# A change to a kernel

A Trainium2 kernel in raw Bass. Each change is traced through the code before it is run; then its result is given, and at the end why.

## The inputs

From the reference program:

~~~python
kernel_name = 'mk_gnn_preln_d1_gnn_r32_e89b06'
~~~

The reference program's inputs, by name, type and shape:

~~~text
x: float32 [3125, 128]
src: int32 [103125]
dst: int32 [103125]
edge_attr_64: float32 [103125, 64]
L0_gnn_Wf1: float32 [320, 128]
L0_gnn_bf1: float32 [128]
L0_gnn_Ws1: float32 [320, 128]
L0_gnn_bs1: float32 [128]
L0_gnn_gamma1: float32 [128]
L0_gnn_beta1: float32 [128]
L0_gnn_rmean1: float32 [128]
L0_gnn_rvar1: float32 [128]
L0_gnn_Wf2: float32 [320, 128]
L0_gnn_bf2: float32 [128]
L0_gnn_Ws2: float32 [320, 128]
L0_gnn_bs2: float32 [128]
L0_gnn_gamma2: float32 [128]
L0_gnn_beta2: float32 [128]
L0_gnn_rmean2: float32 [128]
L0_gnn_rvar2: float32 [128]
~~~

## The kernel

This version passes the check below. Parts that the changes do not touch are left out, as marked.

~~~python
from contextlib import ExitStack
import concourse.bass as bass
from concourse import mybir
F32 = mybir.dt.float32
I32 = mybir.dt.int32
ALU = mybir.AluOpType
ACT = mybir.ActivationFunctionType
AX_X = mybir.AxisListType.X
P = 128
WINDOW = 64
GROUP = 8
QUAD = 4
QUADS = GROUP // QUAD
UNIT = 5
BANK = 512
EPS = 1e-5
LAYERS = 2
def edge_groups(edges):
    return -(-edges // (P * GROUP))
def padded_nodes(nodes):
    return -(-(nodes + WINDOW + 1) // (P * UNIT)) * P * UNIT
def cgconv_kernel(nc, nodes, edges, x_rows, x_cols, src_cols, dst_cols, dst_row, edge_feats, w_src, w_dst,
                  w_edge, bias, params, out):
    F = x_rows.shape[1]
    FE = edge_feats.shape[0]
    C = 2 * F
    NODES = x_rows.shape[0]
    BLOCKS = NODES // P
    UNITS = BLOCKS // UNIT
    UCOLS = UNIT * P
    GROUPS = dst_cols.shape[1] // GROUP
    TILES = GROUPS * GROUP
    QN = GROUPS * QUADS
    GE = GROUP * P
    QC = QUAD * C
    CHUNKS = [(c, min(BANK, NODES - c)) for c in range(0, NODES, BANK)]
    NCH = len(CHUNKS)
    assert F == P and FE + WINDOW == P and GROUPS > 3
    source_table = [nc.dram_tensor(f"source_table{l}", (NODES, C), F32).ap() for l in range(LAYERS)]
    target_table = [nc.dram_tensor(f"target_table{l}", (NODES, C), F32).ap() for l in range(LAYERS)]
    with ExitStack() as ctx:
        def sb(name, shape, dt=F32):
            return ctx.enter_context(nc.sbuf_tensor(name, shape, dt))
        def sem(name):
            return ctx.enter_context(nc.semaphore(name))
        rows = sb("rows", [P, BLOCKS, F])
        xT = sb("xT", [P, NODES])
        hT = sb("hT", [P, NODES])
        sums = sb("sums", [P, NODES])
        counts = sb("counts", [P, NODES])
        inverse = sb("inverse", [P, NODES])
        update = sb("update", [P, 2, UCOLS])
        stats = sb("stats", [P, BLOCKS, 6])
        moments = sb("moments", [P, BLOCKS, 2])
        deviation = sb("deviation", [P, BLOCKS])
        rstd = sb("rstd", [P, BLOCKS])
        wsrc = sb("wsrc", [P, LAYERS, C])
        wdst = sb("wdst", [P, LAYERS, C])
# ... lines 59 to 65 left out
        ident = sb("ident", [P, P])
        ones = sb("ones", [P, P])
# ... lines 68 to 70 left out
        dst_i = sb("dst_i", [P, TILES], I32)
# ... lines 72 to 81 left out
        src_i = sb("src_i", [P, 2, GROUP], I32)
        gathered = sb("gathered", [P, 4, QC])
        z = sb("z", [P, 4, QC])
        soft = sb("soft", [P, 4, QC])
        message = sb("message", [P, 4, QUAD * F])
        onehot = sb("onehot", [P, 2, GROUP * WINDOW])
        clipped = sb("clipped", [P, 2, WINDOW])
        slot_i = sb("slot_i", [P, 2], I32)
        all_onehot = rows[:, :, :].rearrange("p b f -> p (b f)")
        ps = ctx.enter_context(nc.psum_tensor("ps", [P, 8 * BANK], F32))
        Z_AT = [0, QC]
        SUM_AT = [4 * BANK, 5 * BANK]
        CNT_AT = [6 * BANK, 7 * BANK]
        UNIT_AT = [0, 3 * BANK]
        x_landed = [sem(f"x_landed{u}") for u in range(UNITS)]
        xT_landed = sem("xT_landed")
        targets_landed = sem("targets_landed")
        source_weights_landed = sem("source_weights_landed")
        weights_landed = sem("weights_landed")
        params_landed = sem("params_landed")
        filled = sem("filled")
        constants_ready = sem("constants_ready")
# ... lines 104 to 130 left out
        z_added = sem("z_added")
        act_step = sem("act_step")
        logs_ready = sem("logs_ready")
        soft_ready = sem("soft_ready")
        gates_ready = sem("gates_ready")
        messages_ready = sem("messages_ready")
        onehot_ready = sem("onehot_ready")
        quads_summed = sem("quads_summed")
        sums_added = sem("sums_added")
        counted = sem("counted")
        inverted = sem("inverted")
        g_loaded = sem("g_loaded")
        g_open = sem("g_open")
        g_rows = sem("g_rows")
        g_z = sem("g_z")
        g_dve = sem("g_dve")
        g_act = sem("g_act")
        g_chunk = sem("g_chunk")
        g_added = sem("g_added")
        inverse_step = sem("inverse_step")
        update_half = sem("update_half")
        nodes_updated = sem("nodes_updated")
# ... lines 153 to 155 left out
        PLAN = [("t", 0, 0)]
# ... lines 157 to 161 left out
        def takes(eng_kind, item):
            return sum((k == "d") == (eng_kind == "dve") for k, *_ in PLAN[:PLAN.index(item) + 1])
        USES = [-(-GROUPS // 2), GROUPS // 2]
        def landings(layer, q, i):
            return i + (layer * USES[q] + 1)
        LAST_GROUP = GROUPS - 1
        SPARE = TILES - -(-edges // P)
        LAST_SLOT = 2 * (LAST_GROUP % 2) + 1
        assert SPARE < QUAD and (GROUPS < 4 or GROUPS % 2)
        def rows_value(layer, q, h, i):
            value = landings(layer, q, i) * 16 * QUAD
            if 2 * q + h == LAST_SLOT:
                last = isinstance(i, int) and 2 * i + q == LAST_GROUP
                value = value - 16 * SPARE * (layer + last)
            return value
        def table_unit(table, u):
            return table[u * UCOLS:(u + 1) * UCOLS, :].rearrange("(k p) c -> p k c", p=P)
        def wait_taken(eng, item):
            kind = "dve" if item[0] == "d" else "act"
            eng.wait_ge(dve_took if kind == "dve" else act_took, takes(kind, item))
        def stage_total(layer, s):
            return 16 * (layer + 1) * len(range(s, UNITS, 2))
        def stage(table, u):
            ring = gathered if table == 0 else z
            flat = ring[:, :, :].rearrange("p s c -> p (s c)")
            at = (u % 2) * UNIT * C
            return flat[:, at:at + UNIT * C].rearrange("p (k c) -> p k c", c=C)
        def stage_wait(eng, layer, table, u):
            before = layer * len(range(u % 2, UNITS, 2)) + u // 2
            if before:
                eng.wait_ge(stage_stored[table][u % 2], 16 * before)
        def run_groups(eng, step, ahead):
            peel = 2 + ahead // 2 * 2
            last = peel + (GROUPS - 1 - peel) // 2 * 2
            for g in range(peel):
                step(g, g % 2, g // 2)
            with eng.Fori(peel // 2, last // 2) as i:
                step(2 * i, 0, i)
                step(2 * i + 1, 1, i)
            for g in range(last, GROUPS + ahead):
                step(g, g % 2, g // 2)
        def is_sorted(eng):
            eng.wait_ge(flag_ready, 1)
            return eng.value_load(sorted_flag[0:1, 0:1], min_val=0, max_val=1)
        @block.sync
        def _(sp):
            for u in range(UNITS):
                sp.dma_start(rows[:, u * UNIT:(u + 1) * UNIT, :],
                             x_rows[u * UCOLS:(u + 1) * UCOLS, :].rearrange("(k p) f -> p k f", p=P))\
                    .then_inc(x_landed[u], 16)
            sp.dma_start(dst_i[:, :], dst_cols).then_inc(targets_landed, 16)
            sp.dma_start(wdst[:, :, :], w_dst.rearrange("l p c -> p l c")).then_inc(weights_landed, 16)
            for s in range(2):
                sp.dma_start(right[WINDOW:P, :, s, :], w_edge.rearrange("l p c -> p l c"))\
                    .then_inc(weights_landed, 16)
            sp.dma_start(biasb[:, :, :], bias.rearrange("l c -> (l c)").rearrange("(a l c) -> a l c", a=1, l=LAYERS)
                         .broadcast_to([P, LAYERS, C])).then_inc(weights_landed, 16)
            def store_table(layer, table, dram):
                for u in range(UNITS):
                    wait_taken(sp, ("sd"[table], layer, u))
                    sp.dma_start(table_unit(dram, u), stage(table, u)).then_inc(stage_stored[table][u % 2], 16)
            def load_edges(layer, g, q, i):
                if isinstance(g, int) and g < 2:
                    if layer:
                        sp.wait_ge(z_ready, layer * QN)
                        for s in range(4):
                            sp.wait_ge(rows_landed[s], rows_value(layer - 1, s // 2, s % 2, USES[s // 2] - 1))
# ... lines 229 to 241 left out
            def load_window(layer, g, q):
                first = sp.value_load(dst_i[0:1, bass.ds(g * GROUP, 1)], min_val=0, max_val=nodes - 1)
                sp.dma_start(right[0:WINDOW, layer, q, :], target_table[layer][bass.ds(first, WINDOW), :])\
                    .then_inc(window_landed[q], 16)
            def group_loads(layer):
                def step(g, q, i):
                    if not (isinstance(g, int) and g < 2):
                        load_edges(layer, g, q, i)
                    load_window(layer, g, q)
                return step
            def target_stored(layer):
                store_table(layer, 1, target_table[layer])
                for s in range(2):
                    sp.wait_ge(stage_stored[1][s], stage_total(layer, s))
            def general_loads(layer):
                with sp.Fori(0, TILES) as t:
                    T = t + layer * TILES
                    sp.wait_ge(g_added, T * NCH + 1)
                    sp.sem_inc(loads_open, 1)
                    sp.dma_start(slot_i[:, 0:1], src_cols[:, bass.ds(t, 1)],
                                 allow_slow_non_contiguous=True).then_inc(g_loaded, 16)
                    sp.dma_start(slot_i[:, 1:2], dst_cols[:, bass.ds(t, 1)],
                                 allow_slow_non_contiguous=True).then_inc(g_loaded, 16)
                    sp.dma_start(left[WINDOW:P, 0, 0:P], edge_feats[:, bass.ds(t * P, P)])\
                        .then_inc(g_loaded, 16)
# ... lines 267 to 294 left out
        def _(pool):
            nc.gpsimd.memset(eps[:, :], EPS).then_inc(constants_ready, 1)
            nc.gpsimd.memset(ones[:, :], 1.0).then_inc(constants_ready, 1)
            nc.gpsimd.memset(ident[:, :], 0.0).then_inc(filled, 1)
            pool.wait_ge(filled, 1)
            nc.gpsimd.affine_select(out=ident[:, :], in_=ident[:, :], compare_op=ALU.not_equal, fill=1.0,
                                    base=0, pattern=[[-1, P]], channel_multiplier=1)\
                .then_inc(constants_ready, 1)
            nc.gpsimd.iota(part_id[:, :], [[0, 1]], base=0, channel_multiplier=1,
                           allow_small_or_imprecise_dtypes=True).then_inc(constants_ready, 1)
            nc.gpsimd.iota(node_ids[:, :], [[1, NODES]], base=0, channel_multiplier=0,
                           allow_small_or_imprecise_dtypes=True).then_inc(constants_ready, 1)
            nc.gpsimd.memset(counts[:, :], 0.0).then_inc(constants_ready, 1)
            nc.gpsimd.memset(inverse[:, :], 1.0).then_inc(constants_ready, 1)
            nc.gpsimd.memset(sums[:, :], 0.0).then_inc(g_added, 1)
            def gathers(layer):
                def step(g, q, i):
                    pool.wait_ge(src_landed[q], 16 * landings(layer, q, i))
                    for h in range(QUADS):
                        n = g * QUADS + h + layer * QN
                        slot = 2 * q + h
                        if not (isinstance(n, int) and n < 4):
                            pool.wait_ge(z_added, n - 3)
                        pool.sem_inc(gather_open, 1)
                        last = isinstance(g, int) and g == LAST_GROUP and h == QUADS - 1
                        for k in range(QUAD - SPARE * last):
                            t = h * QUAD + k
                            pool.indirect_dma_start(
                                out=gathered[:, slot, k * C:(k + 1) * C], out_offset=None,
                                in_=source_table[layer],
                                in_offset=bass.IndirectOffsetOnAxis(ap=src_i[:, q, t:t + 1], axis=0))\
                                .then_inc(rows_landed[slot], 16)
                return step
            def general_gathers(layer):
                with pool.Fori(0, TILES) as t:
                    T = t + layer * TILES
                    pool.wait_ge(g_loaded, (T + 1) * 48)
                    pool.sem_inc(g_open, 1)
                    for k, table in enumerate((source_table, target_table)):
                        pool.indirect_dma_start(
                            out=gathered[:, 0, k * C:(k + 1) * C], out_offset=None, in_=table[layer],
                            in_offset=bass.IndirectOffsetOnAxis(ap=slot_i[:, k:k + 1], axis=0))\
                            .then_inc(g_rows, 16)
            flag = None
            for layer in range(LAYERS):
                if layer:
                    pool.wait_ge(update_half, layer * UNITS)
                    nc.gpsimd.memset(sums[:, :], 0.0).then_inc(cleared, 1)
                for s in range(2):
                    pool.wait_ge(stage_stored[0][s], stage_total(layer, s))
                if flag is None:
                    flag = is_sorted(pool)
                with pool.If(flag == 1):
                    run_groups(pool, gathers(layer), 0)
                with pool.Else():
                    general_gathers(layer)
        @block.scalar
        def _(act):
            act.dma_start(par[:, :, :], params).then_inc(params_landed, 16)
            act.dma_start(wsrc[:, :, :], w_src.rearrange("l p c -> p l c")).then_inc(source_weights_landed, 16)
            act.wait_ge(params_landed, 16)
            act.wait_ge(constants_ready, 1)
            nc.scalar.activation(spread[:, :], par[:, :, 3], ACT.Sqrt, bias=eps[:, 0:1]).then_inc(spread_done, 1)
            def take_rows(u):
                act.wait_ge(unit_made, PLAN.index(("t", 0, u)) + 1)
                at = UNIT_AT[PLAN.index(("t", 0, u)) % 2]
                nc.scalar.activation(hT[:, u * UCOLS:(u + 1) * UCOLS], ps[:, at:at + UCOLS], ACT.Relu)\
                    .then_inc(act_took, 1)
            for u in range(UNITS):
                act.wait_ge(moments_ready, (u + 1) * UNIT)
                blocks = slice(u * UNIT, (u + 1) * UNIT)
                nc.scalar.activation(deviation[:, blocks], moments[:, blocks, 1], ACT.Sqrt, bias=eps[:, 0:1])\
                    .then_inc(deviation_ready, 1)
            nc.scalar.preload_act_table_set("natural_log_exp_and_others")
            def take_source(layer, u):
                i = PLAN.index(("s", layer, u))
                act.wait_ge(unit_made, i + 1)
                stage_wait(act, layer, 0, u)
                at = UNIT_AT[i % 2]
                nc.scalar.activation(stage(0, u), ps[:, at:at + UNIT * C].rearrange("p (k c) -> p k c", c=C),
                                     ACT.Copy).then_inc(act_took, 1)
            def softplus_gates(layer):
                def gate(n, s):
                    act.wait_ge(soft_ready, n + 1)
                    half = soft[:, s, :].rearrange("p (t c) -> p t c", c=C)[:, :, 0:F]
                    nc.scalar.activation(half, half, ACT.Exp, scale=-1.0).then_inc(gates_ready, 1)
                def step(g, q, i):
                    for h in range(QUADS):
                        n = g * QUADS + h + layer * QN
                        s = 2 * q + h
                        if not (isinstance(g, int) and g >= GROUPS):
                            act.wait_ge(z_added, n + 1)
                            if not (isinstance(n, int) and n < 4):
                                act.wait_ge(messages_ready, n - 3)
                            nc.scalar.activation(soft[:, s, :], z[:, s, :], ACT.Abs).then_inc(act_step, 1)
                            act.wait_ge(act_step, 2 * n + 1)
                            nc.scalar.activation(soft[:, s, :], soft[:, s, :], ACT.Exp, scale=-1.0)\
                                .then_inc(act_step, 1)
                            act.wait_ge(act_step, 2 * n + 2)
                            nc.scalar.activation(soft[:, s, :], soft[:, s, :], ACT.Ln, bias=1.0)\
                                .then_inc(logs_ready, 1)
                            if not (isinstance(g, int) and g == 0 and h == 0):
                                gate(n - 1, (s - 1) % 4)
                        elif g == GROUPS and h == 0:
                            gate(n - 1, (s - 1) % 4)
                return step
            def general_softplus(layer):
                with act.Fori(0, TILES) as t:
                    T = t + layer * TILES
                    act.wait_ge(g_dve, T * 5 + 2)
                    nc.scalar.activation(soft[:, 0, 0:C], z[:, 1, 0:C], ACT.Abs).then_inc(g_act, 1)
                    act.wait_ge(g_act, T * 4 + 1)
                    nc.scalar.activation(soft[:, 0, 0:C], soft[:, 0, 0:C], ACT.Exp, scale=-1.0).then_inc(g_act, 1)
                    act.wait_ge(g_act, T * 4 + 2)
                    nc.scalar.activation(soft[:, 0, 0:C], soft[:, 0, 0:C], ACT.Ln, bias=1.0).then_inc(g_act, 1)
                    act.wait_ge(g_dve, T * 5 + 4)
                    nc.scalar.activation(soft[:, 0, 0:F], soft[:, 0, 0:F], ACT.Exp, scale=-1.0).then_inc(g_act, 1)
            flag = None
            for layer in range(LAYERS):
                for kind, l, u in PLAN:
                    if l == layer and kind == "t":
                        take_rows(u)
                    elif l == layer and kind == "s":
                        take_source(layer, u)
                if flag is None:
                    flag = is_sorted(act)
                with act.If(flag == 1):
                    run_groups(act, softplus_gates(layer), 1)
                with act.Else():
                    general_softplus(layer)
        @block.vector
        def _(dve):
            def row_moments(u):
                dve.wait_ge(x_landed[u], 16)
                for b in range(u * UNIT, (u + 1) * UNIT):
                    nc.vector.bn_stats(stats[:, b, :], rows[:, b, :]).then_inc(stats_ready, 1)
                for b in range(u * UNIT, (u + 1) * UNIT):
                    dve.wait_ge(stats_ready, b + 1)
                    nc.vector.bn_aggr(moments[:, b, :], stats[:, b, :]).then_inc(moments_ready, 1)
            def norm_rows(u):
                dve.wait_ge(deviation_ready, u + 1)
                blocks = slice(u * UNIT, (u + 1) * UNIT)
                nc.vector.reciprocal(rstd[:, blocks], deviation[:, blocks]).then_inc(rstd_ready, 1)
                dve.wait_ge(rstd_ready, u + 1)
                for b in range(u * UNIT, (u + 1) * UNIT):
                    nc.vector.tensor_scalar(rows[:, b, :], rows[:, b, :], moments[:, b, 0:1], rstd[:, b:b + 1],
                                            ALU.subtract, ALU.mult).then_inc(normed, 1)
# ... lines 442 to 450 left out
            dve.wait_ge(targets_landed, 16)
            nc.vector.tensor_copy(dst_f[:, :], dst_i[:, :]).then_inc(base_step, 1)
            nc.vector.tensor_copy(base_row[0:1, :], dst_i[0:1, 0:TILES:GROUP]).then_inc(base_row_ready, 1)
            dve.wait_ge(base_spread, 1)
            nc.vector.tensor_copy(base[:, :], ps[:, CNT_AT[1]:CNT_AT[1] + GROUPS]).then_inc(base_step, 1)
            dve.wait_ge(base_step, 2)
            dve.wait_ge(constants_ready, 7)
            nc.vector.tensor_scalar(window_ids[:, :], base[:, :], part_id[:, 0:1], None, ALU.add)\
                .then_inc(base_step, 1)
            nc.vector.tensor_tensor(dst_rel[:, :].rearrange("p (g t) -> p g t", t=GROUP),
                                    dst_f[:, :].rearrange("p (g t) -> p g t", t=GROUP),
                                    base[:, :].unsqueeze(2).broadcast_to([P, GROUPS, GROUP]),
                                    ALU.subtract).then_inc(base_step, 1)
            dve.wait_ge(base_step, 4)
            nc.vector.tensor_scalar(in_window[:, :], dst_rel[:, :], 0.0, None, ALU.is_ge).then_inc(base_step, 1)
            dve.wait_ge(base_step, 5)
            nc.vector.scalar_tensor_tensor(out=in_window[:, :], in0=dst_rel[:, :], scalar=float(WINDOW - 1),
# ... lines 468 to 474 left out
            for ap in (wdst[:, :, 0:F], biasb[:, :, 0:F]):
                nc.vector.tensor_scalar(ap, ap, -1.0, None, ALU.mult).then_inc(weights_ready, 1)
            edge_gate = right[WINDOW:P, :, :, :].rearrange("p l s c -> p (l s) c")[:, :, 0:F]
            nc.vector.tensor_scalar(edge_gate, edge_gate, -1.0, None, ALU.mult).then_inc(weights_ready, 1)
            dve.wait_ge(weights_ready, 4)
            def batch_norms():
                dve.wait_ge(spread_done, 1)
                nc.vector.reciprocal(scale[:, :], spread[:, :]).then_inc(affine_step, 1)
                dve.wait_ge(affine_step, 1)
                nc.vector.tensor_tensor(scale[:, :], scale[:, :], par[:, :, 0], ALU.mult).then_inc(affine_step, 1)
                dve.wait_ge(affine_step, 2)
                nc.vector.tensor_tensor(meanscale[:, :], scale[:, :], par[:, :, 2], ALU.mult).then_inc(affine_step, 1)
                dve.wait_ge(affine_step, 3)
                nc.vector.tensor_tensor(shift[:, :], par[:, :, 1], meanscale[:, :], ALU.subtract)\
                    .then_inc(affine_step, 1)
                dve.wait_ge(affine_step, 4)
            def take_target(layer):
                for u in range(UNITS):
                    i = PLAN.index(("d", layer, u))
                    dve.wait_ge(unit_made, i + 1)
                    stage_wait(dve, layer, 1, u)
                    at = UNIT_AT[i % 2]
                    nc.vector.tensor_tensor(stage(1, u),
                                            ps[:, at:at + UNIT * C].rearrange("p (k c) -> p k c", c=C),
                                            biasb[:, layer, :].unsqueeze(1).broadcast_to([P, UNIT, C]),
                                            ALU.add).then_inc(dve_took, 1)
            def messages(layer):
                def spread_targets(g, q, i):
                    dve.wait_ge(dst_landed[q], 16 * landings(layer, q, i))
                    if not (isinstance(g, int) and g < 2):
                        dve.wait_ge(z_ready, (g - 1) * QUADS + layer * QN)
                    nc.vector.tensor_scalar(left[0:WINDOW, q, :], dst_b[:, q, :],
                                            window_ids[0:WINDOW, bass.ds(g, 1)], None, ALU.is_equal)\
                        .then_inc(spread_ready, 1)
                def add_rows(n, k, s):
                    dve.wait_ge(z_ready, n + 1)
                    dve.wait_ge(rows_landed[s], k)
                    at = Z_AT[s % 2]
                    nc.vector.tensor_tensor(z[:, s, :], ps[:, at:at + QC], gathered[:, s, :], ALU.add)\
                        .then_inc(z_added, 1)
                def softplus(n, s):
                    dve.wait_ge(logs_ready, n + 1)
                    nc.vector.scalar_tensor_tensor(out=soft[:, s, :], in0=z[:, s, :], scalar=0.0,
                                                   in1=soft[:, s, :], op0=ALU.max, op1=ALU.add)\
                        .then_inc(soft_ready, 1)
                def product(n, s, early):
                    dve.wait_ge(gates_ready, n + 1)
                    if not early:
                        dve.wait_ge(quads_summed, n - 3)
                    halves = soft[:, s, :].rearrange("p (t c) -> p t c", c=C)
                    nc.vector.tensor_tensor(message[:, s, :].rearrange("p (t f) -> p t f", f=F),
                                            halves[:, :, 0:F], halves[:, :, F:C], ALU.mult)\
                        .then_inc(messages_ready, 1)
                def edge_onehot(g, q):
                    if not (isinstance(g, int) and g < 2):
                        dve.wait_ge(quads_summed, (g - 1) * QUADS + layer * QN)
                    nc.vector.tensor_tensor(
                        onehot[:, q, :].rearrange("p (t w) -> p t w", w=WINDOW),
                        node_ids[:, 0:WINDOW].unsqueeze(1).broadcast_to([P, GROUP, WINDOW]),
                        dst_rel[:, bass.ds(g * GROUP, GROUP)].unsqueeze(2).broadcast_to([P, GROUP, WINDOW]),
                        ALU.is_equal).then_inc(onehot_ready, 1)
                def add_sums(g, q):
                    first = dve.value_load(dst_i[0:1, bass.ds(g * GROUP, 1)], min_val=0, max_val=nodes - 1)
                    dve.wait_ge(quads_summed, (g + 1) * QUADS + layer * QN)
                    if isinstance(g, int) and g + layer == 0:
                        dve.wait_ge(g_added, 1)
                    else:
                        dve.wait_ge(sums_added, g + layer * GROUPS)
                    if layer == 0:
                        win = counts[:, bass.ds(first, WINDOW)]
                        nc.vector.tensor_tensor(win, win, ps[:, CNT_AT[q]:CNT_AT[q] + WINDOW], ALU.add)\
                            .then_inc(counted, 1)
                    win = sums[:, bass.ds(first, WINDOW)]
                    nc.vector.tensor_tensor(win, win, ps[:, SUM_AT[q]:SUM_AT[q] + WINDOW], ALU.add)\
                        .then_inc(sums_added, 1)
                    if layer == 0:
                        dve.wait_ge(counted, 2 * g + 1)
                        nc.vector.tensor_scalar(clipped[:, q, :], counts[:, bass.ds(first, WINDOW)], 1.0, None,
                                                ALU.max).then_inc(counted, 1)
                        dve.wait_ge(counted, 2 * g + 2)
                        nc.vector.reciprocal(inverse[:, bass.ds(first, WINDOW)], clipped[:, q, :])\
                            .then_inc(inverted, 1)
                def step(g, q, i):
                    known = isinstance(g, int)
                    if known and g == 0:
                        spread_targets(0, 0, 0)
                    if not (known and g >= GROUPS - 1):
                        spread_targets(g + 1, 1 - q, i + q)
                    for h in range(QUADS):
                        n = g * QUADS + h + layer * QN
                        own = g * QUADS + h if known else QN // 2
                        s = 2 * q + h
                        if own < QN:
                            add_rows(n, rows_value(layer, q, h, i), s)
                        if 1 <= own <= QN:
                            softplus(n - 1, (s - 1) % 4)
                        if 2 <= own <= QN + 1:
                            product(n - 2, (s - 2) % 4, own - 2 < 4 and layer == 0)
                    if not (known and g >= GROUPS):
                        edge_onehot(g, q)
                    if not (known and not 2 <= g < GROUPS + 2):
                        add_sums(g - 2, q)
                return step
            def general_messages(layer):
                dve.wait_ge(constants_ready, 7)
                with dve.Fori(0, TILES) as t:
                    T = t + layer * TILES
                    dve.wait_ge(g_z, T + 1)
                    dve.wait_ge(g_rows, (T + 1) * 32)
                    nc.vector.tensor_tensor(z[:, 0, 0:C], ps[:, 0:C], gathered[:, 0, 0:C], ALU.add)\
                        .then_inc(g_dve, 1)
                    dve.wait_ge(g_dve, T * 5 + 1)
                    nc.vector.tensor_tensor(z[:, 1, 0:C], z[:, 0, 0:C], gathered[:, 0, C:2 * C], ALU.add)\
                        .then_inc(g_dve, 1)
                    nc.vector.tensor_scalar(all_onehot, node_ids[:, :], dst_f[:, bass.ds(t, 1)], None,
                                            ALU.is_equal).then_inc(g_dve, 1)
                    dve.wait_ge(g_act, T * 4 + 3)
                    nc.vector.scalar_tensor_tensor(out=soft[:, 0, 0:C], in0=z[:, 1, 0:C], scalar=0.0,
                                                   in1=soft[:, 0, 0:C], op0=ALU.max, op1=ALU.add)\
                        .then_inc(g_dve, 1)
                    dve.wait_ge(g_act, T * 4 + 4)
                    nc.vector.tensor_tensor(message[:, 0, 0:F], soft[:, 0, 0:F], soft[:, 0, F:C], ALU.mult)\
                        .then_inc(g_dve, 1)
                    for c, (at, width) in enumerate(CHUNKS):
                        dve.wait_ge(g_chunk, T * NCH + c + 1)
                        if layer == 0:
                            nc.vector.tensor_tensor(counts[:, at:at + width], counts[:, at:at + width],
                                                    ps[:, CNT_AT[0]:CNT_AT[0] + width], ALU.add)
                        nc.vector.tensor_tensor(sums[:, at:at + width], sums[:, at:at + width],
                                                ps[:, SUM_AT[0]:SUM_AT[0] + width], ALU.add)\
                            .then_inc(g_added, 1)
                    dve.wait_ge(g_added, (T + 1) * NCH + 1)
            def update_nodes(layer):
                for u in range(UNITS):
                    cols = slice(u * UCOLS, (u + 1) * UCOLS)
                    i = layer * UNITS + u
                    nc.vector.scalar_tensor_tensor(out=update[:, u % 2, :], in0=sums[:, cols],
                                                   scalar=scale[:, layer:layer + 1], in1=inverse[:, cols],
                                                   op0=ALU.mult, op1=ALU.mult).then_inc(update_half, 1)
                    dve.wait_ge(update_half, i + 1)
                    nc.vector.scalar_tensor_tensor(out=hT[:, cols], in0=update[:, u % 2, :],
                                                   scalar=shift[:, layer:layer + 1], in1=hT[:, cols],
                                                   op0=ALU.add, op1=ALU.add).then_inc(nodes_updated, 1)
            flag = None
            for layer in range(LAYERS):
# ... lines 620 to 632 left out
                    flag = is_sorted(dve)
                for s in range(2):
                    dve.wait_ge(stage_stored[1][s], stage_total(layer, s))
                with dve.If(flag == 1):
                    run_groups(dve, messages(layer), 2)
                    dve.wait_ge(sums_added, (layer + 1) * GROUPS)
                    dve.wait_ge(inverted, GROUPS)
                with dve.Else():
                    general_messages(layer)
                    dve.wait_ge(g_added, (layer + 1) * TILES * NCH + 1)
                    if layer == 0:
                        nc.vector.tensor_scalar(inverse[:, :], counts[:, :], 1.0, None, ALU.max)\
                            .then_inc(inverse_step, 1)
                        dve.wait_ge(inverse_step, 1)
                        nc.vector.reciprocal(inverse[:, :], inverse[:, :]).then_inc(inverse_step, 1)
                    dve.wait_ge(inverse_step, 2)
                update_nodes(layer)
        @block.tensor
        def _(pe):
            def make(i):
                kind, layer, u = PLAN[i]
                if i >= 2:
                    wait_taken(pe, PLAN[i - 2])
                at = UNIT_AT[i % 2]
                if kind == "t":
                    pe.wait_ge(normed, (u + 1) * UNIT)
                elif layer:
                    pe.wait_ge(nodes_updated, (layer - 1) * UNITS + u + 1)
                else:
                    wait_taken(pe, ("t", 0, u))
                for k in range(UNIT):
                    b = u * UNIT + k
                    if kind == "t":
                        last = nc.tensor.transpose(ps[:, at + k * P:at + (k + 1) * P], rows[:, b, :], ident[:, :])
                    else:
                        last = nc.tensor.matmul(ps[:, at + k * C:at + (k + 1) * C], hT[:, b * P:(b + 1) * P],
                                                (wsrc if kind == "s" else wdst)[:, layer, :],
                                                start=True, stop=True)
                last.then_inc(unit_made, 1)
            def index_products():
                pe.wait_ge(base_row_ready, 1)
                nc.tensor.matmul(ps[:, CNT_AT[1]:CNT_AT[1] + GROUPS], ones[0:1, :], base_row[0:1, :],
                                 start=True, stop=True).then_inc(base_spread, 1)
                pe.wait_ge(in_window_ready, 1)
                nc.tensor.matmul(ps[0:1, CNT_AT[1] + GROUPS:CNT_AT[1] + GROUPS + 1], in_window_n[:, 0:1],
                                 ones[:, 0:1], start=True, stop=True).then_inc(in_window_summed, 1)
            def products(layer):
                def multiply(g, q, i, h):
                    n = g * QUADS + h + layer * QN
                    if h == 0:
                        pe.wait_ge(feats_landed[q], 16 * landings(layer, q, i))
                        pe.wait_ge(window_landed[q], 16 * landings(layer, q, i))
                        pe.wait_ge(spread_ready, g + (layer * GROUPS + 1))
                    if not (isinstance(n, int) and n < 2):
                        pe.wait_ge(z_added, n - 1)
                    for k in range(QUAD):
                        e = (h * QUAD + k) * P
                        last = nc.tensor.matmul(ps[:, Z_AT[h] + k * C:Z_AT[h] + (k + 1) * C],
                                                left[:, q, e:e + P], right[:, layer, q, :],
                                                start=True, stop=True)
                    last.then_inc(z_ready, 1)
                def add_up(g, q, h):
                    n = g * QUADS + h + layer * QN
                    s = 2 * q + h
                    pe.wait_ge(messages_ready, n + 1)
                    if h == 0:
                        pe.wait_ge(onehot_ready, g + (layer * GROUPS + 1))
                        if not (isinstance(g, int) and g + layer * GROUPS < 2):
                            pe.wait_ge(sums_added, g + (layer * GROUPS - 1))
                    for k in range(QUAD):
                        t = h * QUAD + k
                        hot = onehot[:, q, t * WINDOW:(t + 1) * WINDOW]
                        if layer == 0:
                            nc.tensor.matmul(ps[:, CNT_AT[q]:CNT_AT[q] + WINDOW], ones[:, :], hot,
                                             start=(t == 0), stop=(t == GROUP - 1))
                        last = nc.tensor.matmul(ps[:, SUM_AT[q]:SUM_AT[q] + WINDOW],
                                                message[:, s, k * F:(k + 1) * F], hot,
                                                start=(t == 0), stop=(t == GROUP - 1))
                    last.then_inc(quads_summed, 1)
                def step(g, q, i):
                    known = isinstance(g, int)
                    for h in range(QUADS):
                        if not (known and g >= GROUPS):
                            multiply(g, q, i, h)
                        if not (known and g < 2):
                            add_up(g - 2, q, h)
                return step
            def general_products(layer):
                with pe.Fori(0, TILES) as t:
                    T = t + layer * TILES
                    pe.wait_ge(g_loaded, (T + 1) * 48)
                    nc.tensor.matmul(ps[:, 0:C], left[WINDOW:P, 0, 0:P], right[WINDOW:P, layer, 0, :],
                                     start=True, stop=True).then_inc(g_z, 1)
                    pe.wait_ge(g_dve, (T + 1) * 5)
                    for c, (at, width) in enumerate(CHUNKS):
                        pe.wait_ge(g_added, T * NCH + (c + 1))
                        if layer == 0:
                            nc.tensor.matmul(ps[:, CNT_AT[0]:CNT_AT[0] + width], ones[:, :],
                                             all_onehot[:, at:at + width], start=True, stop=True)
                        nc.tensor.matmul(ps[:, SUM_AT[0]:SUM_AT[0] + width], message[:, 0, 0:F],
                                         all_onehot[:, at:at + width], start=True, stop=True)\
                            .then_inc(g_chunk, 1)
            pe.wait_ge(constants_ready, 3)
            flag = None
            for layer in range(LAYERS):
                for i, (kind, l, u) in enumerate(PLAN):
                    if l == layer:
                        if layer == 0 and kind == "s" and u == 0:
                            pe.wait_ge(weights_ready, 1)
                        if layer == 0 and kind == "d" and u == 0:
                            index_products()
                            pe.wait_ge(weights_ready, 4)
                        make(i)
                for item in PLAN:
                    if item[1] == layer and item[0] != "t" and item[2] == UNITS - 1:
                        wait_taken(pe, item)
                if flag is None:
                    flag = is_sorted(pe)
                with pe.If(flag == 1):
                    run_groups(pe, products(layer), 2)
                with pe.Else():
                    general_products(layer)
def laid_out(x, src, dst, edge_attr_64, weights):
    import numpy as np
    nodes, edges = x.shape[0], src.shape[0]
    NN, TILES = padded_nodes(nodes), edge_groups(edges) * GROUP
    x_rows = np.zeros((NN, x.shape[1]), x.dtype)
    x_rows[:nodes] = x
    s = np.zeros((TILES * P,), np.int32)
    s[:edges] = src
    d = np.full((TILES * P,), NN - 1, np.int32)
    d[:edges] = dst
    e = np.zeros((edge_attr_64.shape[1], TILES * P), edge_attr_64.dtype)
    e[:, :edges] = edge_attr_64.T
    F = x.shape[1]
    w = [np.concatenate([weights[f"Wf{l}"], weights[f"Ws{l}"]], axis=1) for l in (1, 2)]
    return {
        "x_rows": x_rows,
        "x_cols": np.ascontiguousarray(x_rows.T),
        "src_cols": np.ascontiguousarray(s.reshape(TILES, P).T),
        "dst_cols": np.ascontiguousarray(d.reshape(TILES, P).T),
        "dst_row": d,
        "edge_feats": e,
        "w_src": np.stack([m[F:2 * F] for m in w]),
        "w_dst": np.stack([m[:F] for m in w]),
        "w_edge": np.stack([m[2 * F:] for m in w]),
        "bias": np.stack([np.concatenate([weights[f"bf{l}"], weights[f"bs{l}"]]) for l in (1, 2)]),
        "params": np.ascontiguousarray(np.stack(
            [np.stack([weights[f"{n}{l}"] for n in ("gamma", "beta", "rmean", "rvar")], axis=1) for l in (1, 2)],
            axis=1)),
    }
def kernel(**inputs):
# ... lines 785 to 790 left out
    nodes, edges = a["x"].shape[0], a["src"].shape[0]
    nc = bacc.Bacc("TRN2", target_bir_lowering=False, num_devices=1)
    args = {n: nc.dram_tensor(n, v.shape, mybir.dt.from_np(v.dtype), kind="ExternalInput").ap()
            for n, v in arrays.items()}
    out = nc.dram_tensor("out", arrays["x_cols"].shape, F32, kind="ExternalOutput").ap()
    cgconv_kernel(nc, nodes, edges, out=out, **args)
# ... lines 797 to 799 left out
~~~

## The check

Each version is built for the chip and then run in the instruction-level simulator with its race detector on. The run must end, and the outputs must be finite and agree with the reference within bounds. A version can fail by a data race, a semaphore race, a deadlock, NaN or inf, wrong values, a read of memory that it has not written, or a refusal by the build. The simulator fills memory that was never written with NaN and refuses most reads of bytes that still belong to an earlier tile.

## Change 1, to the kernel above

~~~diff
--- before.py
+++ after.py
@@ -49,6 +49,7 @@
         sums = sb("sums", [P, NODES])
         counts = sb("counts", [P, NODES])
         inverse = sb("inverse", [P, NODES])
+        inverse_rows = sb("inverse_rows", [P, BLOCKS])
         update = sb("update", [P, 2, UCOLS])
         stats = sb("stats", [P, BLOCKS, 6])
         moments = sb("moments", [P, BLOCKS, 2])
@@ -85,7 +86,6 @@
         soft = sb("soft", [P, 4, QC])
         message = sb("message", [P, 4, QUAD * F])
         onehot = sb("onehot", [P, 2, GROUP * WINDOW])
-        clipped = sb("clipped", [P, 2, WINDOW])
         slot_i = sb("slot_i", [P, 2], I32)
         all_onehot = rows[:, :, :].rearrange("p b f -> p (b f)")
         ps = ctx.enter_context(nc.psum_tensor("ps", [P, 8 * BANK], F32))
@@ -93,6 +93,7 @@
         SUM_AT = [4 * BANK, 5 * BANK]
         CNT_AT = [6 * BANK, 7 * BANK]
         UNIT_AT = [0, 3 * BANK]
+        INVERSE_SLOTS = 4
         x_landed = [sem(f"x_landed{u}") for u in range(UNITS)]
         xT_landed = sem("xT_landed")
         targets_landed = sem("targets_landed")
@@ -137,8 +138,11 @@
         onehot_ready = sem("onehot_ready")
         quads_summed = sem("quads_summed")
         sums_added = sem("sums_added")
-        counted = sem("counted")
-        inverted = sem("inverted")
+        group_counted = sem("group_counted")
+        counts_added = sem("counts_added")
+        counts_turned = sem("counts_turned")
+        inverse_made = sem("inverse_made")
+        inverse_taken = sem("inverse_taken")
         g_loaded = sem("g_loaded")
         g_open = sem("g_open")
         g_rows = sem("g_rows")
@@ -167,7 +171,7 @@
         LAST_GROUP = GROUPS - 1
         SPARE = TILES - -(-edges // P)
         LAST_SLOT = 2 * (LAST_GROUP % 2) + 1
-        assert SPARE < QUAD and (GROUPS < 4 or GROUPS % 2)
+        assert SPARE < QUAD
         def rows_value(layer, q, h, i):
             value = landings(layer, q, i) * 16 * QUAD
             if 2 * q + h == LAST_SLOT:
@@ -305,7 +309,6 @@
             nc.gpsimd.iota(node_ids[:, :], [[1, NODES]], base=0, channel_multiplier=0,
                            allow_small_or_imprecise_dtypes=True).then_inc(constants_ready, 1)
             nc.gpsimd.memset(counts[:, :], 0.0).then_inc(constants_ready, 1)
-            nc.gpsimd.memset(inverse[:, :], 1.0).then_inc(constants_ready, 1)
             nc.gpsimd.memset(sums[:, :], 0.0).then_inc(g_added, 1)
             def gathers(layer):
                 def step(g, q, i):
@@ -409,6 +412,12 @@
                     nc.scalar.activation(soft[:, 0, 0:C], soft[:, 0, 0:C], ACT.Ln, bias=1.0).then_inc(g_act, 1)
                     act.wait_ge(g_dve, T * 5 + 4)
                     nc.scalar.activation(soft[:, 0, 0:F], soft[:, 0, 0:F], ACT.Exp, scale=-1.0).then_inc(g_act, 1)
+            def take_inverse():
+                for c, (at, width) in enumerate(CHUNKS):
+                    act.wait_ge(inverse_made, c + 1)
+                    bank = c % INVERSE_SLOTS * BANK
+                    nc.scalar.activation(inverse[:, at:at + width], ps[:, bank:bank + width], ACT.Copy)\
+                        .then_inc(inverse_taken, 1)
             flag = None
             for layer in range(LAYERS):
                 for kind, l, u in PLAN:
@@ -422,6 +431,8 @@
                     run_groups(act, softplus_gates(layer), 1)
                 with act.Else():
                     general_softplus(layer)
+                if layer == 0:
+                    take_inverse()
         @block.vector
         def _(dve):
             def row_moments(u):
@@ -454,7 +465,7 @@
             dve.wait_ge(base_spread, 1)
             nc.vector.tensor_copy(base[:, :], ps[:, CNT_AT[1]:CNT_AT[1] + GROUPS]).then_inc(base_step, 1)
             dve.wait_ge(base_step, 2)
-            dve.wait_ge(constants_ready, 7)
+            dve.wait_ge(constants_ready, 6)
             nc.vector.tensor_scalar(window_ids[:, :], base[:, :], part_id[:, 0:1], None, ALU.add)\
                 .then_inc(base_step, 1)
             nc.vector.tensor_tensor(dst_rel[:, :].rearrange("p (g t) -> p g t", t=GROUP),
@@ -498,6 +509,12 @@
                                             ps[:, at:at + UNIT * C].rearrange("p (k c) -> p k c", c=C),
                                             biasb[:, layer, :].unsqueeze(1).broadcast_to([P, UNIT, C]),
                                             ALU.add).then_inc(dve_took, 1)
+            def invert_counts():
+                dve.wait_ge(counts_turned, 1)
+                nc.vector.tensor_scalar(inverse_rows[:, :], ps[:, CNT_AT[0]:CNT_AT[0] + BLOCKS], 1.0, None, ALU.max)\
+                    .then_inc(inverse_step, 1)
+                dve.wait_ge(inverse_step, 1)
+                nc.vector.reciprocal(inverse_rows[:, :], inverse_rows[:, :]).then_inc(inverse_step, 1)
             def messages(layer):
                 def spread_targets(g, q, i):
                     dve.wait_ge(dst_landed[q], 16 * landings(layer, q, i))
@@ -540,26 +557,25 @@
                         dve.wait_ge(g_added, 1)
                     else:
                         dve.wait_ge(sums_added, g + layer * GROUPS)
-                    if layer == 0:
-                        win = counts[:, bass.ds(first, WINDOW)]
-                        nc.vector.tensor_tensor(win, win, ps[:, CNT_AT[q]:CNT_AT[q] + WINDOW], ALU.add)\
-                            .then_inc(counted, 1)
                     win = sums[:, bass.ds(first, WINDOW)]
                     nc.vector.tensor_tensor(win, win, ps[:, SUM_AT[q]:SUM_AT[q] + WINDOW], ALU.add)\
                         .then_inc(sums_added, 1)
-                    if layer == 0:
-                        dve.wait_ge(counted, 2 * g + 1)
-                        nc.vector.tensor_scalar(clipped[:, q, :], counts[:, bass.ds(first, WINDOW)], 1.0, None,
-                                                ALU.max).then_inc(counted, 1)
-                        dve.wait_ge(counted, 2 * g + 2)
-                        nc.vector.reciprocal(inverse[:, bass.ds(first, WINDOW)], clipped[:, q, :])\
-                            .then_inc(inverted, 1)
+                def add_counts(g, q):
+                    first = dve.value_load(dst_i[0:1, bass.ds(g * GROUP, 1)], min_val=0, max_val=nodes - 1)
+                    dve.wait_ge(group_counted, g + 1)
+                    if not (isinstance(g, int) and g == 0):
+                        dve.wait_ge(counts_added, g)
+                    win = counts[:, bass.ds(first, WINDOW)]
+                    nc.vector.tensor_tensor(win, win, ps[:, CNT_AT[q]:CNT_AT[q] + WINDOW], ALU.add)\
+                        .then_inc(counts_added, 1)
                 def step(g, q, i):
                     known = isinstance(g, int)
                     if known and g == 0:
                         spread_targets(0, 0, 0)
                     if not (known and g >= GROUPS - 1):
                         spread_targets(g + 1, 1 - q, i + q)
+                    if layer == 0 and known and g == GROUPS:
+                        add_counts(g - 1, 1 - q)
                     for h in range(QUADS):
                         n = g * QUADS + h + layer * QN
                         own = g * QUADS + h if known else QN // 2
@@ -570,13 +586,17 @@
                             softplus(n - 1, (s - 1) % 4)
                         if 2 <= own <= QN + 1:
                             product(n - 2, (s - 2) % 4, own - 2 < 4 and layer == 0)
+                        if layer == 0 and own == QN:
+                            invert_counts()
                     if not (known and g >= GROUPS):
                         edge_onehot(g, q)
+                    if layer == 0 and not (known and not 1 <= g < GROUPS):
+                        add_counts(g - 1, 1 - q)
                     if not (known and not 2 <= g < GROUPS + 2):
                         add_sums(g - 2, q)
                 return step
             def general_messages(layer):
-                dve.wait_ge(constants_ready, 7)
+                dve.wait_ge(constants_ready, 6)
                 with dve.Fori(0, TILES) as t:
                     T = t + layer * TILES
                     dve.wait_ge(g_z, T + 1)
@@ -608,6 +628,8 @@
                 for u in range(UNITS):
                     cols = slice(u * UCOLS, (u + 1) * UCOLS)
                     i = layer * UNITS + u
+                    if layer == 0:
+                        dve.wait_ge(inverse_taken, -(-(u + 1) * UCOLS // BANK))
                     nc.vector.scalar_tensor_tensor(out=update[:, u % 2, :], in0=sums[:, cols],
                                                    scalar=scale[:, layer:layer + 1], in1=inverse[:, cols],
                                                    op0=ALU.mult, op1=ALU.mult).then_inc(update_half, 1)
@@ -636,16 +658,11 @@
                 with dve.If(flag == 1):
                     run_groups(dve, messages(layer), 2)
                     dve.wait_ge(sums_added, (layer + 1) * GROUPS)
-                    dve.wait_ge(inverted, GROUPS)
                 with dve.Else():
                     general_messages(layer)
                     dve.wait_ge(g_added, (layer + 1) * TILES * NCH + 1)
                     if layer == 0:
-                        nc.vector.tensor_scalar(inverse[:, :], counts[:, :], 1.0, None, ALU.max)\
-                            .then_inc(inverse_step, 1)
-                        dve.wait_ge(inverse_step, 1)
-                        nc.vector.reciprocal(inverse[:, :], inverse[:, :]).then_inc(inverse_step, 1)
-                    dve.wait_ge(inverse_step, 2)
+                        invert_counts()
                 update_nodes(layer)
         @block.tensor
         def _(pe):
@@ -676,6 +693,24 @@
                 pe.wait_ge(in_window_ready, 1)
                 nc.tensor.matmul(ps[0:1, CNT_AT[1] + GROUPS:CNT_AT[1] + GROUPS + 1], in_window_n[:, 0:1],
                                  ones[:, 0:1], start=True, stop=True).then_inc(in_window_summed, 1)
+            def turn_counts():
+                for b in range(BLOCKS):
+                    last = nc.tensor.matmul(ps[:, CNT_AT[0] + b:CNT_AT[0] + b + 1],
+                                            counts[0:1, b * P:(b + 1) * P], ones[0:1, 0:1], start=True, stop=True)
+                last.then_inc(counts_turned, 1)
+            def spread_inverse(chunks):
+                pe.wait_ge(inverse_step, 2)
+                for c in chunks:
+                    if c >= INVERSE_SLOTS:
+                        pe.wait_ge(inverse_taken, c - INVERSE_SLOTS + 1)
+                    at, width = CHUNKS[c]
+                    bank = c % INVERSE_SLOTS * BANK
+                    for k in range(0, width, P):
+                        b = (at + k) // P
+                        last = nc.tensor.matmul(ps[:, bank + k:bank + k + P],
+                                                inverse_rows[:, b:b + 1].broadcast_to([P, P]),
+                                                ident[:, :], start=True, stop=True)
+                    last.then_inc(inverse_made, 1)
             def products(layer):
                 def multiply(g, q, i, h):
                     n = g * QUADS + h + layer * QN
@@ -702,20 +737,35 @@
                     for k in range(QUAD):
                         t = h * QUAD + k
                         hot = onehot[:, q, t * WINDOW:(t + 1) * WINDOW]
-                        if layer == 0:
-                            nc.tensor.matmul(ps[:, CNT_AT[q]:CNT_AT[q] + WINDOW], ones[:, :], hot,
-                                             start=(t == 0), stop=(t == GROUP - 1))
                         last = nc.tensor.matmul(ps[:, SUM_AT[q]:SUM_AT[q] + WINDOW],
                                                 message[:, s, k * F:(k + 1) * F], hot,
                                                 start=(t == 0), stop=(t == GROUP - 1))
                     last.then_inc(quads_summed, 1)
+                def count(g, q):
+                    pe.wait_ge(onehot_ready, g + 1)
+                    if not (isinstance(g, int) and g < 2):
+                        pe.wait_ge(counts_added, g - 1)
+                    for t in range(GROUP):
+                        last = nc.tensor.matmul(ps[:, CNT_AT[q]:CNT_AT[q] + WINDOW], ones[:, :],
+                                                onehot[:, q, t * WINDOW:(t + 1) * WINDOW],
+                                                start=(t == 0), stop=(t == GROUP - 1))
+                    last.then_inc(group_counted, 1)
                 def step(g, q, i):
                     known = isinstance(g, int)
+                    if layer == 0 and known and g == GROUPS:
+                        count(g - 1, 1 - q)
+                        pe.wait_ge(counts_added, GROUPS)
+                        turn_counts()
                     for h in range(QUADS):
                         if not (known and g >= GROUPS):
                             multiply(g, q, i, h)
+                            if layer == 0 and h == 1 and not (known and g < 1):
+                                count(g - 1, 1 - q)
                         if not (known and g < 2):
                             add_up(g - 2, q, h)
+                    if layer == 0 and known and g == GROUPS:
+                        pe.wait_ge(z_added, QN)
+                        spread_inverse(range(min(NCH, INVERSE_SLOTS)))
                 return step
             def general_products(layer):
                 with pe.Fori(0, TILES) as t:
@@ -750,8 +800,14 @@
                     flag = is_sorted(pe)
                 with pe.If(flag == 1):
                     run_groups(pe, products(layer), 2)
+                    if layer == 0:
+                        spread_inverse(range(min(NCH, INVERSE_SLOTS), NCH))
                 with pe.Else():
                     general_products(layer)
+                    if layer == 0:
+                        pe.wait_ge(g_added, TILES * NCH + 1)
+                        turn_counts()
+                        spread_inverse(range(NCH))
 def laid_out(x, src, dst, edge_attr_64, weights):
     import numpy as np
     nodes, edges = x.shape[0], src.shape[0]
~~~

### Trace

1. The hunks, in order.
   - `inverse_rows` [P, BLOCKS] is added and `clipped` removed. `INVERSE_SLOTS = 4` names banks 0 to 3.
   - Semaphores `counted` and `inverted` go. `group_counted`, `counts_added`, `counts_turned`, `inverse_made` and `inverse_taken` come.
   - The assert no longer demands odd GROUPS.
   - Pool no longer fills `inverse`; the `constants_ready` waits fall from 7 to 6.
   - ACT gains `take_inverse`: it reads banks 0 to 3 and writes `inverse`.
   - DVE gains `invert_counts` (bank 6 to `inverse_rows`) and `add_counts` (CNT banks to `counts`). `add_sums` loses its counting part.
   - `update_nodes` waits `inverse_taken` in layer 0. The general path calls `invert_counts`.
   - PE gains `turn_counts` (bank 6), `spread_inverse` (banks 0 to 3) and `count` (banks 6, 7). `add_up` loses its counting.

2. Constants. The remaining increments of `constants_ready` are eps, ones, the ident select, part_id, node_ids and counts: six. `dve.wait_ge(constants_ready, 6)` needs all six, so `counts` is zeroed before `add_counts`. `inverse` is now first written by ACT over all CHUNKS, which cover NODES. The last unit's wait is ceil(UNITS*640/512) = NCH, so layer 1 also reads written bytes. Closed.

3. Arithmetic. `turn_counts` multiplies lhsT `counts[0:1, 128 columns]` (K=1, M=128) by a 1x1 one, so column b of bank 6 holds counts of block b by partition. All partitions of `counts` agree because lhsT of `count` is all ones. `invert_counts` clips and inverts BLOCKS columns. `spread_inverse` uses lhsT inverse_rows[k,b] repeated over m and rhs ident: out[m,n] = inv[n]. Each output is 128 columns inside one bank, and the operands are SBUF fp32. The values are right, and each start=True product is complete by itself, so clearing written bits in the bank harms nothing.

4. Can the new count chain deadlock?
   - First trips: PE step 1 calls `count(0, 0)`, waiting `onehot_ready` 1, given by DVE step 0. DVE step 1 runs `edge_onehot(1)`, then `add_counts(0)` waiting `group_counted` 1.
   - Middle, g=6: PE `count(5)` waits `onehot_ready` 6 (DVE step 5) and `counts_added` 4 (`add_counts(3)`, DVE step 4). DVE `edge_onehot(6)` waits `quads_summed` 10, the end of `add_up(4)`, issued in PE step 6 after `count(5)`. Nothing points back.
   - Last, g=GROUPS: PE `count(GROUPS-1)` waits `onehot_ready` GROUPS from DVE step GROUPS-1, then `counts_added` GROUPS, given at the head of DVE step GROUPS. DVE then reaches `invert_counts` after `softplus` and `product(QN-2)`, whose `quads_summed` QN-5 is already issued. PE's `z_added` QN comes from DVE step GROUPS-1. No cycle.

5. Is `onehot` overwritten while `count` reads it? Slot q at g was used by group g-2. `count(g-2)` is issued in PE step g-1, before `add_up(g-2,1)`, which gives the `quads_summed` value that `edge_onehot(g)` awaits. The Trainium skill's TensorE page states that matmuls start and complete in program order, so the read is over. Closed.

6. Banks 6 and 7. `count(g)` waits `counts_added` g-1, so group g-2's read of that bank is done. `turn_counts` waits `counts_added` GROUPS before writing bank 6. `invert_counts` waits `counts_turned`. The in-place reciprocal waits `inverse_step` 1. PE reads `inverse_rows` only after `inverse_step` 2. Closed.

7. Banks 0 to 3 on entry. QC = 1024, so Z spans banks 0 to 3. `spread_inverse` waits `z_added` QN, after DVE's last read of Z. Within the ring, chunk c waits `inverse_taken` c-3, so the previous tenant of its bank has been read. ACT's last gate does not depend on the spread, so chunks from 4 on can be taken. Closed.

8. Banks 0 to 3 on exit: who orders ACT's last reads before layer 1's products? UNIT_AT is 0 and 3*BANK and UNIT*C = 1280 columns, so a unit writes banks 0 to 2 (half of 2) or banks 3 to 5. After `spread_inverse` PE goes to `make` for layer 1. Its printed waits are `wait_taken(pe, PLAN[i - 2])` and `pe.wait_ge(nodes_updated, (layer - 1) * UNITS + u + 1)`.
   - The rest of PLAN is left out. If layers come in order, the item two before layer 1's first is a layer 0 item, and its take precedes `take_inverse`. It proves nothing about inverse reads.
   - `nodes_updated` 1 comes from DVE's unit 0, which waited only `inverse_taken` ceil(640/512) = 2: chunks 0 and 1.
   - PE's own ring waits prove only `inverse_taken` NCH-4.

9. Take NODES = 2560 as a trial: UNITS 4, NCH 5; PE's last ring wait is `inverse_taken` 1. With three items per unit in layer 0, i = 12 for the first of layer 1, so its place is UNIT_AT[0], columns 0 to 1279. Known finished on ACT: chunks 0 and 1. Not known finished: chunk 2 (bank 2, columns 1024 to 1535), chunk 3 (bank 3), chunk 4 (bank 0, columns 0 to 511). The products write columns 0 to 511 while `take_inverse` may still read chunk 4 there, and columns 1024 to 1279 against chunk 2. No semaphore orders either pair.

10. Does another size close it? With NODES = 3200, UNITS 5 and NCH 7, i = 15 is odd, so the first unit writes banks 3 to 5; chunk 3 in bank 3 needs `inverse_taken` 4, while PE's waits give 3 and DVE's give 2. The next unit is in banks 0 to 2: at u=1 the wait is 3, and chunk 4 in bank 0 needs 5. It is closed when NCH is 2 (NODES = 640), where both chunks are taken for unit 0. At 1280 the trial has i = 6 and chunk 2 in bank 2 is exposed. The value of NODES is not worked out here.

11. Could time hide it? Chunks 0 to 3 are spread in step GROUPS and probably read well before DVE's updates. Chunks from 4 on are spread after the last `add_up`, whose `quads_summed` also releases DVE's final `add_sums` and update of unit 0. ACT's read of chunk 4 and DVE's two 640-column operations therefore run side by side. Luck in time is not an order; the Trainium skill's PSUM page says overlapping accesses by two engines to one bank and quadrant raise a collision error and that the hardware does not arbitrate.

12. Remaining places. Even GROUPS: `run_groups` takes `last` from parity and `LAST_SLOT` is formed from GROUPS, so no trip is lost. ACT's `inverse` write against DVE's read is ordered by `inverse_taken`. In the `flag == 1` arm `update_nodes` reads `sums` only after `sums_added`. Space shrinks with `clipped` or grows by a few bytes per block.

13. Weighing: counting, values and slots hold. The one fault is step 8: layer 1's unit products reuse banks 0 to 3 on evidence of only the first chunks, while ACT may still read the last ones. A detector that follows semaphore order should report a race between TensorE's write and ScalarE's read. The doubts are the unprinted PLAN, the value of NODES, which is not worked out here, and timing if the detector judges by overlap.

Verdict before the run: it fails with a data race (chance of passing: 30 in 100).

### Result

The version failed with a data race.

~~~text
PsumBankConflict: PSUM bank conflict (core 0): PE WRITE(ps) and the earlier Activation READ(ps) both use PSUM bank 3, partitions 0-31, and nothing orders them: the earlier instruction is Activation instruction #830 and engine PE is only synchronized with Activation instructions through #829.
Prior Instruction I-1157 : ACT Activation wait:S[inverse_made]>=4 out=[dt.float32@inverse_set+1536:[[3200, 128], [1, 512]]] in=[dt.float32@ps_set+1536:[[4096, 128], [1, 512]], 0, 1, 0] func=ActivationFunctionType.Copy  update:S[inverse_taken]++1
Current Instruction I-3155 :  PE Matmult wait:S[nodes_updated]>=1 out=[dt.float32@ps_set+1536:[[4096, 128], [1, 256]]] in=[dt.float32@wsrc_set+256:[[512, 128], [1, 256]], dt.float32@hT_set:[[3200, 128], [1, 128]]] start_tensor_calc=True stop_tensor_calc=True tile_size=(128, 128) tile_position=(0, 0) 
~~~

## Trying a fix

Steps 8 and 10 found this fault. ACT #830, waiting `inverse_made` 4, reads chunk 3 in bank 3; PE knows only #829, `inverse_taken` 3. The matmul after `nodes_updated` 1 overwrites that bank. PE needs `inverse_taken` NCH before any layer 1 product, which covers every bank.

~~~diff
--- before.py
+++ after.py
@@ -786,4 +786,6 @@
             flag = None
             for layer in range(LAYERS):
+                if layer:
+                    pe.wait_ge(inverse_taken, NCH)
                 for i, (kind, l, u) in enumerate(PLAN):
                     if l == layer:
~~~

ACT gives `inverse_taken` NCH after its last read of banks 0 to 3, so every layer 1 product then follows those reads on both branches. `take_inverse` needs only spreads that PE has already issued, so the wait adds no cycle. The increments come from ACT alone and total NCH. No space or semaphore is added. A second fault hidden behind the first report remains the main doubt. Chance of passing: 88 in 100.

The patched version passed the check.

The pass confirms that waiting for `inverse_taken` NCH orders ACT's copies before layer 1's products; the patched version was not run on a chip. It cures the fault. For the first unit it asks more than needed: banks 3 to 5 need only 4 of the 7 copies, so a possible overlap with the last three is given up. A wait in `make`, 4 for that unit and 7 for the next, would also do. The general path was not shown to run.

## Why change 1 failed

The rule that decides the case: two engines that use one PSUM bank in the same 32-partition quadrant need an order between them, even where their columns differ. The PSUM page of the Trainium skill adds that a TensorE write and a ScalarE read there at once raise `PSUM_COLLISION`, with wrong data and no arbitration. A chip is harmed if the two overlap.

Before the change ACT did not fill `inverse` from these banks. Their last layer 0 readers, DVE's Z additions, precede `nodes_updated` on DVE.

The trace in hindsight. The forecast before the first run was right. Step 8 decided it, and step 10 had the exact case: with NODES 3200, PE's waits give 7 - 4 = 3 and DVE's ceil(640/512) = 2.

Steps 9 and 10 rested on a guess at the left-out PLAN and on trial values of NODES; the result shows NODES at 3200 and the first layer 1 unit at bank 3. Step 11 stressed chunk 4; the reported pair is chunk 3. The doubt whether the detector judges by overlap is settled: the message objects that "nothing orders them". The bank 0 exposure of chunk 4 in step 10 is the same fault, and the patched version's wait for 7 covers it too.

To carry over. When a change adds a reader of PSUM banks at the end of a phase, check that the next phase's first writer of each bank on another engine is ordered after the last read of that bank, by a wait of its own or through other waits. A ring wait proves the reads only up to the slot count before the end, here 3 of 7.
